# A change to a kernel

A Trainium2 kernel in Tile for eight cores. Each change is traced through the code before it is run; then its result is given, and at the end why.

## The inputs

From the reference program:

~~~python
kernel_name = 'mk_vit_tower_cls_d1_tok_img256_r4_722f26'
~~~

The reference program's inputs, by name, type and shape, before any split over the cores:

~~~text
x: bfloat16 [4, 64, 128, 64]
cls_tok: bfloat16 [1, 1, 64]
L0_tok_W: bfloat16 [64, 1152]
L0_attn_Wq: bfloat16 [64, 64]
L0_attn_bq: bfloat16 [64]
L0_attn_Wk: bfloat16 [64, 64]
L0_attn_bk: bfloat16 [64]
L0_attn_Wv: bfloat16 [64, 64]
L0_attn_bv: bfloat16 [64]
L0_attn_beta: bfloat16 [2]
L0_ffn_Wg: bfloat16 [64, 8]
L0_ffn_bg: bfloat16 [8]
L0_ffn_W1: bfloat16 [8, 64, 256]
L0_ffn_b1: bfloat16 [8, 256]
L0_ffn_W2: bfloat16 [8, 256, 64]
L0_ffn_b2: bfloat16 [8, 64]
~~~

## The kernel

This version passes the check below.

~~~python
import math
import ml_dtypes
import numpy as np
import concourse.bass as bass
import concourse.tile as tile
from concourse import mybir
BF = mybir.dt.bfloat16
F32 = mybir.dt.float32
ALU = mybir.AluOpType
ACT = mybir.ActivationFunctionType
AX = mybir.AxisListType
EPS = 1e-5
SCALES = (24.0, 720.0)
C_ID, C_AVG, C_CEN, C_I2, C_BSEL, C_END = 0, 128, 256, 320, 384, 512
LOGIT_BOUND = 60.0
def input_shard_spec():
    return {"x": (("core_a", "core_b"), None, None, None)}
def _bf(a):
    return np.ascontiguousarray(a.astype(ml_dtypes.bfloat16))
def _dft():
    c = np.zeros((36, 32))
    t = np.arange(16)
    rows = [np.cos(2 * np.pi * f * t / 16) / 4 for f in range(9)]
    rows += [-np.sin(2 * np.pi * f * t / 16) / 4 * (0 < f < 8) for f in range(9)]
    for q in range(2):
        for f in range(18):
            for jh in range(2):
                for h in range(2):
                    for j in range(4):
                        c[q * 18 + f, q * 16 + jh * 8 + j * 2 + h] = rows[f][8 * h + 4 * jh + j]
    return _bf(c)
def _consts():
    c = np.zeros((128, C_END))
    c[:, C_ID:C_ID + 128] = np.eye(128)
    c[:, C_AVG:C_AVG + 128] = np.kron(np.eye(2), np.ones((64, 64)) / 64.0)
    cen = np.eye(64) - np.ones((64, 64)) / 64.0
    c[:, C_CEN:C_CEN + 64] = np.concatenate([cen, cen], 0)
    c[:, C_I2:C_I2 + 64] = np.concatenate([np.eye(64), np.eye(64)], 0)
    for p in (65, 66):
        c[0, C_BSEL + p] = 1
    for p in (67, 68):
        c[1, C_BSEL + p] = 1
    return _bf(c)
def _trig(pos, first):
    pos = np.asarray(pos, np.float64)
    r = [np.full(pos.shape, first)]
    for T in SCALES:
        r += [np.cos(2 * np.pi * pos / T), np.sin(2 * np.pi * pos / T)]
    return np.stack(r)
def _tables():
    col = np.arange(512)
    nh, k, v = col // 256, (col // 64) % 4, col % 64
    out = []
    for half in range(2):
        own = 1 + v * 16 + half * 8 + nh * 4 + k
        oth = 1 + v * 16 + (1 - half) * 8 + nh * 4 + k
        out.append(np.concatenate([_trig(np.concatenate([own, [0], oth]), 1.0),
                                   _trig(np.concatenate([own, [0]]), 0.0)], 1))
    return _bf(np.stack(out))
def _sel():
    s = np.zeros((2, 128, 2), np.float32)
    s[0, :, 0] = 1.0
    s[1, :, 1] = 1.0
    return s
def kernel(tc: tile.TileContext, ins: dict, outs: list) -> None:
    nc = tc.nc
    out = outs[0]
    x = ins["x"]
    pe, dve, act, pool, sp = nc.tensor, nc.vector, nc.scalar, nc.gpsimd, nc.sync
    fdr = nc.inline_tensor(_dft(), name="dftc")
    cdr = nc.inline_tensor(_consts(), name="cst")
    tdr = nc.inline_tensor(_tables(), name="trig")
    sdr = nc.inline_tensor(_sel(), name="stab")
    with (
        tc.sbuf_pool(name="sb", bufs=1) as sb,
        tc.sbuf_pool(name="wk", bufs=2) as wk,
        tc.psum_pool(name="pb", bufs=2) as pb,
        tc.psum_pool(name="ps", bufs=3) as ps,
        tc.psum_pool(name="pa", bufs=1) as pa,
        tc.manual_schedule(),
    ):
        def big():
            return pb.tile([128, 1024], F32, tag="big", name="big")
        def small():
            return ps.tile([128, 512], F32, tag="small", name="small")
        def acc():
            return pa.tile([128, 512], F32, tag="acc", name="acc")
        row = lambda d: d.rearrange("(o p) -> o p", o=1)
        col = lambda d: d.rearrange("(p o) -> p o", o=1)
        act.preload_act_table_set("natural_log_exp_and_others")
        wf = sb.tile([36, 32, 64], BF, name="wf")
        dft = sb.tile([36, 32], BF, name="dft")
        cst = sb.tile([128, C_END], BF, name="cst")
        wq = sb.tile([64, 64], BF, name="wq")
        wkt = sb.tile([64, 64], BF, name="wkt")
        for q in range(2):
            act.dma_start(out=wf[q * 18:q * 18 + 18],
                          in_=ins["L0_tok_W"][q * 32:q * 32 + 32, :].rearrange("i (f c) -> f i c", c=64))
        half_s = sp.partition_id() % 2
        beta = sb.tile([2, 1], BF, name="beta")
        xt = [sb.tile([128, 8, 4, 64], BF, name=f"xt{g}") for g in range(2)]
        xh = x[0].rearrange("c (hf m jh j) v -> hf jh c m (j v)", hf=2, jh=2, j=4)
        own_src = xh[bass.ds(half_s, 1)].rearrange("a jh c m f -> (a jh) c m f")
        oth_src = xh[bass.ds(1 - half_s, 1)].rearrange("a jh c m f -> (a jh) c m f")
        def xload(g, src):
            for jh in range(2):
                sp.dma_start(out=xt[g][jh * 64:jh * 64 + 64].rearrange("p m j v -> p m (j v)"), in_=src[jh])
        w1 = sb.tile([128, 8, 256], BF, name="w1")
        w2 = sb.tile([128, 8, 2, 64], BF, name="w2")
        xn2t = sb.tile([128, 514], BF, name="xn2t")
        qt = sb.tile([128, 514], BF, name="qt")
        kt = sb.tile([128, 1026], BF, name="kt")
        warm = sb.tile([128, 512], BF, name="warm")
        dve.memset(warm[:], 0.0)
        dve.memset(kt[64:128, :], 0.0)
        dve.memset(w1[64:128].rearrange("p e h -> p (e h)"), 0.0)
        dve.memset(qt[64:128, :], 0.0)
        dve.memset(xn2t[64:128, :], 0.0)
        xload(0, own_src)
        half_row = lambda t, c0, c1: t[bass.ds(half_s, 1), :, c0:c1].rearrange("a r c -> (a r) c")
        sel = sb.tile([128, 2], F32, name="sel")
        tq = sb.tile([69, 513], BF, name="tq")
        sp.dma_start(out=sel[:], in_=half_row(sdr, 0, 2))
        sp.dma_start(out=cst[:], in_=cdr[:, :])
        xload(1, oth_src)
        sp.dma_start(out=tq[64:69, :], in_=half_row(tdr, 1025, 1538))
        sp.dma_start(out=kt[64:69, 0:1025], in_=half_row(tdr, 0, 1025))
        sp.dma_start(out=w1[0:64], in_=ins["L0_ffn_W1"][:, :, :].rearrange("e d h -> d e h"))
        sp.dma_start(out=w1[64:65].rearrange("p e h -> p (e h)"),
                     in_=ins["L0_ffn_b1"][:, :].rearrange("(o e) h -> o (e h)", o=1))
        sp.dma_start(out=w2[:].rearrange("p e c d -> p e (c d)"),
                     in_=ins["L0_ffn_W2"][:, :, :].rearrange("e (p c) d -> p e (c d)", c=2))
        padt = sb.tile([64, 64], BF, name="padt")
        blk8 = sb.tile([64, 8, 64], BF, name="blk8")
        et = [sb.tile([128, 4, 64], BF, name=f"et{g}") for g in range(2)]
        etp = [sb.tile([128, 64], BF, name=f"etp{g}") for g in range(2)]
        ut = [[sb.tile([128, 257], BF, name=f"ut{g}{nh}") for nh in range(2)] for g in range(2)]
        wvv = sb.tile([64, 64], BF, name="wvv")
        bq = sb.tile([64, 1], BF, name="bq")
        wva = sb.tile([69, 65], BF, name="wva")
        clsb = sb.tile([1, 64], BF, name="clsb")
        wg = sb.tile([65, 8], BF, name="wg")
        b2 = sb.tile([8, 64], BF, name="b2")
        pool.dma_start(out=dft[:], in_=fdr[:, :])
        pool.dma_start(out=beta[:], in_=col(ins["L0_attn_beta"][:]))
        pool.dma_start(out=wq[:], in_=ins["L0_attn_Wq"][:, :])
        pool.dma_start(out=wkt[:], in_=ins["L0_attn_Wk"][:, :])
        pool.dma_start(out=padt[:], in_=x[0, :, 127, :])
        pool.dma_start(out=blk8[:].rearrange("p j v -> p (j v)"), in_=x[0, :, 64:72, :].rearrange("c j v -> c (j v)"))
        pool.dma_start(out=bq[:], in_=col(ins["L0_attn_bq"][:]))
        pool.dma_start(out=ut[0][1][0:64, 256:257], in_=col(ins["cls_tok"][0, 0]))
        pool.dma_start(out=wvv[:], in_=ins["L0_attn_Wv"][:, :])
        halfrow = sb.tile([1, 128], BF, name="halfrow")
        eps = sb.tile([128, 1], F32, name="eps")
        mhalf = sb.tile([128, 4], F32, name="mhalf")
        auw = sb.tile([64, 66], BF, name="auw")
        onec = sb.tile([64, 1], F32, name="onec")
        dve.memset(eps[:], EPS)
        dve.memset(halfrow[:], 0.5)
        dve.memset(onec[:], 1.0)
        dve.memset(mhalf[:], -0.5)
        dve.memset(auw[:], 0.0)
        dve.memset(ut[0][0][:, 256:257], 0.0)
        dve.memset(ut[0][1][64:128, 256:257], 0.0)
        dve.memset(wva[:], 0.0)
        dve.memset(wva[64:65, 64:65], 1.0)
        pool.dma_start(out=wva[64:65, 0:64], in_=row(ins["L0_attn_bv"][:]))
        pool.dma_start(out=clsb[:], in_=ins["cls_tok"][0])
        pool.dma_start(out=wg[0:64], in_=ins["L0_ffn_Wg"][:, :])
        pool.dma_start(out=wg[64:65], in_=row(ins["L0_ffn_bg"][:]))
        pool.dma_start(out=b2[:], in_=ins["L0_ffn_b2"][:, :])
        ops = [acc()]
        def fill(n, cols=512, dst=None):
            for _ in range(n):
                pe.matmul((ops[0] if dst is None else dst)[:, 0:cols], lhsT=warm[:, 0:128], rhs=warm[:, 0:cols], start=True, stop=True,
                          skip_group_check=True)
        fill(6)
        wps = [small(), small()]
        weff = sb.tile([128, 4, 128], BF, name="weff")
        wdst = weff[:].rearrange("p j (h q i i2) -> p i2 (j h) q i", h=2, q=2, i2=2)
        for b in range(2):
            for i in range(8):
                ii = 2 * (8 * b + i)
                pe.matmul(wps[b][:, i * 32:i * 32 + 32], lhsT=wf[:, ii:ii + 2, :].rearrange("p a c -> p (a c)"),
                          rhs=dft[:], start=True, stop=True)
        fill(3)
        for b in range(2):
            wsrc = wps[b][:, 0:256].rearrange("p (i q jh t) -> p jh t q i", i=8, q=2, jh=2)
            for i2 in range(2):
                for jh in range(2):
                    d = wdst[jh * 64:jh * 64 + 64, i2, :, :, 8 * b:8 * b + 8]
                    s_ = wsrc[i2 * 64:i2 * 64 + 64, jh]
                    if b:
                        act.copy(d, s_)
                    else:
                        dve.tensor_copy(d, s_)
        sa = auw[:, 0:64]
        uq = sb.tile([128, 2], F32, name="uq")
        ausq = sb.tile([64, 66], F32, name="ausq")
        aus = sb.tile([64, 1], F32, name="aus")
        flag = sb.tile([1, 1], mybir.dt.int32, name="flag")
        dve.tensor_scalar(auw[0:2, 65:66], beta[:], math.sqrt(2.0) / 64.0, None, ALU.mult)
        def conv(g, u, part):
            for j in range(4):
                s = dict(start=(j == 0), stop=(j == 3))
                if part == 0:
                    pe.matmul(u[0][:, 0:320], lhsT=weff[:, j, :], rhs=xt[g][:, 0:5, j, :], **s)
                elif part == 1:
                    pe.matmul(u[1][:, 0:256], lhsT=weff[:, j, :], rhs=xt[g][:, 4:8, j, :], **s)
                else:
                    pe.matmul(u[1][:, 256:320], lhsT=weff[:, j, :], rhs=et[g][:, j, :], start=(j == 0), stop=False)
                    pe.matmul(u[1][:, 256:320], lhsT=weff[:, j, :], rhs=etp[g][:], start=False, stop=(j == 3))
        def tok_copy(g, u, nh, r):
            p = slice(r * 64, r * 64 + 64)
            (act.copy if nh == 0 or (g and r == 0) else dve.tensor_copy)(ut[g][nh][p, 0:256], u[nh][p, r * 64:r * 64 + 256])
        def edge(g):
            for jh in range(2):
                p = slice(jh * 64, jh * 64 + 64)
                dve.tensor_scalar(etp[g][p, :], padt[:], sel[0:64, 1 - g:2 - g], None, ALU.mult)
                dve.tensor_scalar(et[g][p].rearrange("p j v -> p (j v)"),
                                  blk8[:, jh * 4:jh * 4 + 4, :].rearrange("p j v -> p (j v)"), sel[0:64, g:g + 1], None,
                                  ALU.mult)
        W = (257, 256)
        sq = [sb.tile([128, W[g]], BF, name=f"sq{g}") for g in range(2)]
        rstd = [sb.tile([128, W[g]], F32, name=f"rstd{g}") for g in range(2)]
        K0 = (0, 513)
        def center(g, hc):
            for r in range(2):
                pe.matmul(hc[r * 64:r * 64 + 64, 0:W[g]], lhsT=cst[:, C_CEN:C_CEN + 64],
                          rhs=ut[g][r][:, 0:W[g]], start=True, stop=True)
        def square(g, hc):
            act.activation(sq[g][:], hc[:, 0:W[g]], ACT.Square)
        def rms(g, var):
            pe.matmul(var[:, 0:W[g]], lhsT=cst[:, C_AVG:C_AVG + 128], rhs=sq[g][:], start=True, stop=True)
            act.activation(rstd[g][:], var[:, 0:W[g]], ACT.Ln, bias=eps[:])
            act.activation(rstd[g][:], rstd[g][:], ACT.Exp, scale=-0.5)
        def scale(g, hc):
            dve.tensor_tensor(kt[0:64, K0[g]:K0[g] + 256], hc[0:64, 0:256], rstd[g][0:64, 0:256], ALU.mult)
            dve.tensor_tensor(kt[0:64, K0[g] + 256:K0[g] + 256 + W[g]], hc[64:128, 0:W[g]], rstd[g][64:128, :], ALU.mult)
        edge(0)
        u0 = [big(), big()]
        conv(0, u0, 0)
        conv(0, u0, 1)
        aps = small()
        pe.matmul(aps[0:64, 0:64], lhsT=wq[:], rhs=wkt[:], start=True, stop=True)
        pe.matmul(aps[0:64, 64:65], lhsT=wkt[:], rhs=bq[:], start=True, stop=True)
        conv(0, u0, 2)
        for r in range(2):
            tok_copy(0, u0, 0, r)
        dve.tensor_scalar(sa, aps[0:64, 0:64], 0.125, None, ALU.mult)
        dve.tensor_scalar(auw[:, 64:65], aps[0:64, 64:65], 1.0 / 64.0, None, ALU.mult)
        for r in range(2):
            tok_copy(0, u0, 1, r)
        act.activation(ausq[:], auw[:], ACT.Square, accum_out=aus[:])
        hc0 = small()
        center(0, hc0)
        pe.matmul(aps[0:1, 66:67], lhsT=aus[:], rhs=onec[:], start=True, stop=True)
        pe.matmul(aps[:, 65:66], lhsT=cst[0:2, C_BSEL:C_BSEL + 128], rhs=beta[:], start=True, stop=True)
        square(0, hc0)
        dve.tensor_scalar(flag[:], aps[0:1, 66:67], LOGIT_BOUND ** 2 / (3.0 * 64.0 ** 2), None, ALU.is_le)
        safe = nc.values_load(flag[0:1, 0:1], engines=[mybir.EngineType.PE, mybir.EngineType.Activation,
                                                       mybir.EngineType.DVE])
        dve.tensor_scalar(uq[0:64, 0:1], aps[0:64, 64:65], 0.125, None, ALU.mult)
        dve.tensor_copy(uq[64:69, 1:2], aps[64:69, 65:66])
        edge(1)
        var0 = small()
        rms(0, var0)
        u1 = [big(), big()]
        for part in range(3):
            conv(1, u1, part)
        wvp = ps.tile([64, 64], BF, tag="small", name="wvp")
        pe.transpose(wvp[:], wvv[:], cst[0:64, C_ID:C_ID + 64])
        dve.tensor_scalar(qt[64:69, 0:513], tq[64:69, :], uq[64:69, 1:2], None, ALU.mult)
        fill(1)
        tok_copy(1, u1, 0, 0)
        tok_copy(1, u1, 0, 1)
        tok_copy(1, u1, 1, 0)
        scale(0, hc0)
        tok_copy(1, u1, 1, 1)
        g0, g1 = small(), small()
        pe.matmul(g0[0:64, 0:256], lhsT=sa, rhs=kt[0:64, 0:256], start=True, stop=True)
        pe.matmul(g1[0:64, 0:257], lhsT=sa, rhs=kt[0:64, 256:513], start=True, stop=True)
        act.activation(qt[0:64, 0:256], g0[0:64, 0:256], ACT.Identity, bias=uq[0:64, 0:1])
        dve.tensor_copy(wva[0:64, 0:64], wvp[:])
        dve.tensor_scalar(qt[0:64, 256:513], g1[0:64, 0:257], uq[0:64, 0:1], None, ALU.add)
        hc1 = small()
        center(1, hc1)
        square(1, hc1)
        fill(1)
        def maxima():
            var = small()
            rms(1, var)
            scale(1, hc1)
            neg = sb.tile([128, 128], BF, name="neg")
            dve.tensor_scalar(neg[:], cst[:, C_ID:C_ID + 128], -1.0, None, ALU.mult)
            mxr = sb.tile([128, 4], F32, name="mxr")
            mxb = sb.tile([128, 4], BF, name="mxb")
            lastp = small()
            for k in range(4):
                s = big()
                qs = slice(k * 128, k * 128 + 128)
                pe.matmul(s[:, 0:512], lhsT=qt[:, qs], rhs=kt[:, 0:512], start=True, stop=True)
                pe.matmul(s[:, 512:1024], lhsT=qt[:, qs], rhs=kt[:, 512:1024], start=True, stop=True)
                pe.matmul(lastp[:, k:k + 1], lhsT=qt[:, qs], rhs=kt[:, 1024:1025], start=True, stop=True)
                dve.reduce_max(mxr[:, k:k + 1], s[:], AX.X)
            dve.tensor_tensor(mxb[:], mxr[:], lastp[:, 0:4], ALU.max)
            s = big()
            pe.matmul(s[0:1, 0:512], lhsT=qt[:, 512:513], rhs=kt[:, 0:512], start=True, stop=True)
            pe.matmul(s[0:1, 512:1024], lhsT=qt[:, 512:513], rhs=kt[:, 512:1024], start=True, stop=True)
            pe.matmul(lastp[0:1, 4:5], lhsT=qt[:, 512:513], rhs=kt[:, 1024:1025], start=True, stop=True)
            cmx = sb.tile([1, 1], F32, name="cmx")
            dve.reduce_max(cmx[:], s[0:1, :], AX.X)
            dve.tensor_tensor(cmx[:], cmx[:], lastp[0:1, 4:5], ALU.max)
            mrp = small()
            for k in range(4):
                pe.matmul(mrp[64:65, k * 128:k * 128 + 128], lhsT=mxb[:, k:k + 1], rhs=neg[:], start=True, stop=True)
            dve.tensor_copy(qt[64:65, 0:512], mrp[64:65, :])
            dve.tensor_scalar(qt[64:65, 512:513], cmx[:], -1.0, None, ALU.mult)
        with tc.If(safe == 0):
            maxima()
        vsb = sb.tile([128, 8, 65], BF, name="vsb")
        kcol = [j * 128 if j < 4 else j * 128 + 1 for j in range(8)]
        def values(g):
            vps = small()
            for j in range(4):
                c0 = kcol[g * 4 + j]
                pe.matmul(vps[:, j * 65:j * 65 + 65], lhsT=kt[0:69, c0:c0 + 128], rhs=wva[:], start=True, stop=True)
            dve.tensor_copy(vsb[:, g * 4:g * 4 + 4].rearrange("p j d -> p (j d)"), vps[:, 0:260])
        qv = qt[:, 0:512].rearrange("p (nh k v) -> p k nh v", nh=2, k=4)
        def scores(hf, g, parts=1):
            s = big()
            p = wk.tile([128, 4, 256], BF, name=f"p{hf}{g}", bufs=1)
            for j in range(4):
                c0 = kcol[g * 4 + j]
                pe.matmul(s[:, j * 256:j * 256 + 256], lhsT=kt[:, c0:c0 + 128], rhs=qv[:, 2 * hf:2 * hf + 2],
                          start=True, stop=True)
                if (j + 1) % (4 // parts) == 0:
                    a = j + 1 - 4 // parts
                    act.activation(p[:, a:j + 1].rearrange("p a b -> p (a b)"), s[:, a * 256:j * 256 + 256], ACT.Exp)
            return p
        def pv(hf, g, p):
            for kk in range(2):
                for j in range(4):
                    pe.matmul(ops[hf][:, kk * 65:kk * 65 + 65], lhsT=p[:, j, kk * 128:kk * 128 + 128],
                              rhs=vsb[:, g * 4 + j, :], start=(g == 0 and j == 0 and kk == 0), stop=(g == 1 and j == 3),
                              skip_group_check=True)
        ktcb = sb.tile([69, 128], BF, name="ktcb")
        pool.tensor_copy(ktcb[:], kt[0:69, 512:513].to_broadcast([69, 128]))
        half = sb.tile([128, 128], BF, name="half")
        pool.tensor_scalar(half[:], cst[:, C_ID:C_ID + 128], 0.5, None, ALU.mult)
        h2 = sb.tile([128, 5, 64], F32, name="h2")
        mine = sb.tile([128, 5, 64], BF, name="mine")
        wts = sb.tile([128, 5, 8], F32, name="wts")
        wtb = sb.tile([128, 5, 8], BF, name="wtb")
        mv = [sb.tile([128, 3, 2], F32, name=f"mv{hf}") for hf in range(2)]
        vcb = sb.tile([128, 65], BF, name="vcb")
        pc = sb.tile([128, 4], F32, name="pc")
        dg = [sb.tile([128, 128], BF, name=f"dg{k}") for k in range(4)]
        hres = sb.tile([128, 4, 64], F32, name="hres")
        def cls_key():
            cps = small()
            for k in range(4):
                for nh in range(2):
                    c0 = nh * 256 + k * 64
                    pe.matmul(cps[nh * 64:nh * 64 + 64, 65 + k:66 + k], lhsT=qt[:, c0:c0 + 64], rhs=kt[:, 512:513],
                              start=True, stop=True)
            pe.matmul(cps[:, 0:65], lhsT=ktcb[:], rhs=wva[:], start=True, stop=True)
            act.activation(pc[:], cps[:, 65:69], ACT.Exp)
            return cps
        def cls_diag(cps):
            dve.tensor_copy(vcb[:], cps[:, 0:65])
            for k in range(2):
                dve.tensor_scalar(dg[k][:], cst[:, C_ID:C_ID + 128], pc[:, k:k + 1], None, ALU.mult)
            for k in range(2, 4):
                pool.tensor_scalar(dg[k][:], cst[:, C_ID:C_ID + 128], pc[:, k:k + 1], None, ALU.mult)
        def pv_cls(hf):
            for kk in range(2):
                pe.matmul(ops[hf][:, kk * 65:kk * 65 + 65], lhsT=dg[2 * hf + kk][:], rhs=vcb[:], start=False, stop=False,
                          skip_group_check=True)
        def residual():
            hrp = small()
            for k in range(4):
                for nh in range(2):
                    pe.matmul(hrp[nh * 64:nh * 64 + 64, k * 64:k * 64 + 64], lhsT=ut[0][nh][:, k * 64:k * 64 + 64],
                              rhs=cst[:, C_I2:C_I2 + 64], start=True, stop=True)
            dve.tensor_copy(hres[:].rearrange("p k d -> p (k d)"), hrp[:, 0:256])
        pt = {}
        var1 = small()
        rms(1, var1)
        cps = cls_key()
        pt[0, 0] = scores(0, 0)
        pt[1, 0] = scores(1, 0)
        scale(1, hc1)
        values(0)
        cls_diag(cps)
        pool.memset(xn2t[64:65, :], 1.0)
        pool.memset(mv[1][:, 2, :], 1.0)
        pool.memset(mine[:, 4, :], 0.0)
        residual()
        pt[0, 1] = scores(0, 1)
        values(1)
        pv(0, 0, pt[0, 0])
        pv_cls(0)
        pt[1, 1] = scores(1, 1)
        ops.append(small())
        pv(1, 0, pt[1, 0])
        cq = small()
        for j in range(8):
            pe.matmul(cq[:, j:j + 1], lhsT=kt[0:69, kcol[j]:kcol[j] + 128], rhs=qt[0:69, 512:513], start=True, stop=True)
        pe.matmul(cq[0:1, 8:9], lhsT=kt[0:69, 512:513], rhs=qt[0:69, 512:513], start=True, stop=True)
        pq = sb.tile([128, 9], BF, name="pq")
        act.activation(pq[:, 0:8], cq[:, 0:8], ACT.Exp)
        act.activation(pq[0:1, 8:9], cq[0:1, 8:9], ACT.Exp)
        pv(0, 1, pt[0, 1])
        pv_cls(1)
        st = [sb.tile([128, 3, 6], F32, name=f"st{hf}") for hf in range(2)]
        def ln2(hf):
            rinv = sb.tile([128, 3], F32, name=f"rinv{hf}")
            ov = ops[hf][:, 0:130].rearrange("p (k d) -> p k d", k=2)
            dve.reciprocal(rinv[:, 0:2], ov[:, :, 64])
            if hf:
                dve.reciprocal(rinv[0:1, 2:3], cq[0:1, 128:129])
            for i in range(2):
                dve.scalar_tensor_tensor(h2[:, 2 * hf + i, :], ov[:, i, 0:64], rinv[:, i:i + 1], hres[:, 2 * hf + i, :],
                                         ALU.mult, ALU.add)
            if hf:
                dve.scalar_tensor_tensor(h2[0:1, 4, :], cq[0:1, 64:128], rinv[0:1, 2:3], clsb[:], ALU.mult, ALU.add)
        def ln2_stats(hf):
            part = [slice(0, 128), slice(0, 128), slice(0, 1)][0:2 + hf]
            for i, p in enumerate(part):
                dve.bn_stats(st[hf][p, i, :], h2[p, 2 * hf + i, :])
            for i, p in enumerate(part):
                dve.bn_aggr(mv[hf][p, i, :], st[hf][p, i, :])
        def ln2_rstd(hf):
            n = 2 + hf
            rs = sb.tile([128, 3], F32, name=f"rs{hf}")
            if hf == 0:
                act.activation(rs[:, 0:n], mv[hf][:, 0:n, 1], ACT.Ln, bias=eps[:])
                act.activation(rs[:, 0:n], rs[:, 0:n], ACT.Exp, scale=-0.5)
            else:
                dve.tensor_scalar(rs[:, 0:n], mv[hf][:, 0:n, 1], EPS, None, ALU.add)
                pool.tensor_tensor(rs[:, 0:n], rs[:, 0:n], mhalf[:, 0:n], ALU.pow)
            return rs
        xn2 = [[sb.tile([128, 64], BF, name=f"xn2{hf}{i}") for i in range(3)] for hf in range(2)]
        def ln2_apply(hf, rs):
            m = mv[hf]
            for i in range(2):
                dve.tensor_scalar(xn2[hf][i][:], h2[:, 2 * hf + i, :], m[:, i, 0:1], rs[:, i:i + 1],
                                  ALU.subtract, ALU.mult)
            if hf:
                dve.tensor_scalar(xn2[1][2][0:1, :], h2[0:1, 4, :], m[0:1, 2, 0:1], rs[0:1, 2:3],
                                  ALU.subtract, ALU.mult)
        def ln2_turn(hf):
            tp = ps.tile([64, 512], BF, tag="small", name="tp")
            for i in range(2):
                pe.transpose(tp[:, i * 128:i * 128 + 128], xn2[hf][i][:], cst[:, C_ID:C_ID + 128])
            if hf:
                pe.transpose(tp[:, 256:257], xn2[1][2][0:1, :], cst[0:1, C_ID:C_ID + 1])
            w = 257 if hf else 256
            return lambda: dve.tensor_copy(xn2t[0:64, hf * 256:hf * 256 + w], tp[:, 0:w])
        def gate(hf):
            n = 3 if hf else 2
            lg = small()
            if hf:
                dve.memset(lg[:, 16:24], 0.0)
            for i in range(n):
                lh = xn2t[0:65, 512:513] if i == 2 else xn2t[0:65, (2 * hf + i) * 128:(2 * hf + i + 1) * 128]
                m = 1 if i == 2 else 128
                pe.matmul(lg[0:m, i * 8:i * 8 + 8], lhsT=lh, rhs=wg[:], start=True, stop=True)
            lgv = lg[:, 0:n * 8].rearrange("p (n e) -> p n e", e=8)
            m8 = sb.tile([128, 3, 8], F32, name=f"m8{hf}")
            for i in range(n):
                dve.max(m8[:, i, :], lg[:, i * 8:i * 8 + 8])
            sm = sb.tile([128, 3], F32, name=f"sm{hf}")
            dve.tensor_tensor(sm[:, 0:n], m8[:, 0:n, 0], m8[:, 0:n, 1], ALU.add)
            dd = sb.tile([128, 3, 8], F32, name=f"dd{hf}")
            dve.scalar_tensor_tensor(dd[:, 0:n], sm[:, 0:n].unsqueeze(2).to_broadcast([128, n, 8]), -0.5, lgv,
                                     ALU.mult, ALU.add)
            mk = sb.tile([128, 3, 8], F32, name=f"mk{hf}")
            dve.tensor_tensor(mk[:, 0:n], lgv, m8[:, 0:n, 1:2].to_broadcast([128, n, 8]), ALU.is_ge)
            return dd, mk, n
        def gate_tanh(hf, dd, mk, n):
            th = sb.tile([128, 3, 8], F32, name=f"th{hf}")
            act.activation(th[:, 0:n], dd[:, 0:n], ACT.Tanh)
            dve.scalar_tensor_tensor(wts[:, 2 * hf:2 * hf + n], th[:, 0:n], 1.0, mk[:, 0:n], ALU.add, ALU.mult)
            dve.tensor_copy(wtb[:, 2 * hf:2 * hf + n], wts[:, 2 * hf:2 * hf + n])
        def gate_weights(hf):
            wp = small()
            wt = sb.tile([8, 257], BF, name=f"wt{hf}")
            for i in range(2):
                pe.matmul(wp[0:8, i * 128:i * 128 + 128], lhsT=wtb[:, 2 * hf + i, :], rhs=half[:], start=True, stop=True)
            if hf:
                pe.matmul(wp[0:8, 256:257], lhsT=wtb[0:1, 4, :], rhs=half[0:1, 0:1], start=True, stop=True)
                wcb = sb.tile([128, 8], BF, name="wcb")
                pe.matmul(wp[:, 264:272], lhsT=halfrow[:], rhs=wtb[0:1, 4, :], start=True, stop=True)
                dve.tensor_copy(wcb[:], wp[:, 264:272])
            w = 257 if hf else 256
            dve.tensor_copy(wt[:, 0:w], wp[0:8, 0:w])
            return (wt, wcb) if hf else (wt,)
        ln2(0)
        ln2_stats(0)
        rs0 = ln2_rstd(0)
        pv(1, 1, pt[1, 1])
        for j in range(8):
            pe.matmul(cq[0:1, 64:129], lhsT=pq[:, j:j + 1], rhs=vsb[:, j, :], start=(j == 0), stop=False)
        pe.matmul(cq[0:1, 64:129], lhsT=pq[0:1, 8:9], rhs=vcb[0:1, :], start=False, stop=True)
        ln2(1)
        hp0 = big()
        fill(4, dst=hp0)
        ln2_apply(0, rs0)
        ln2_turn(0)()
        ln2_stats(1)
        rs1 = ln2_rstd(1)
        class Experts:
            def __init__(self, hf):
                self.hf, self.cols = hf, slice(hf * 256, hf * 256 + 256)
                self.z = sb.tile([128, 2, 8, 64], BF, name=f"z{hf}")
                self.hb = {}
            def up(self, ep, hp=None):
                hp = big() if hp is None else hp
                for i in range(4):
                    e, c = ep * 2 + i // 2, i % 2
                    pe.matmul(hp[:, i * 256:i * 256 + 256], lhsT=w1[:, e, c::2], rhs=xn2t[:, self.cols],
                              start=True, stop=True)
                hb = wk.tile([128, 4, 256], BF, name="hb", bufs=3)
                act.activation(hb[:].rearrange("p a b -> p (a b)"), hp[:], ACT.Gelu)
                self.hb[ep] = hb
            def down(self, ep):
                hf, hb = self.hf, self.hb[ep]
                if ep == 0:
                    self.f = acc()
                y = small()
                yv = y[:, 0:256].rearrange("p (k e d) -> p k e d", k=2, e=2)
                for i in range(4):
                    e, c = ep * 2 + i // 2, i % 2
                    for kk in range(2):
                        pe.matmul(yv[:, kk, i // 2, :], lhsT=hb[:, i, kk * 128:kk * 128 + 128], rhs=w2[:, e, c, :],
                                  start=(i == 0 and kk == 0), stop=(c == 1), skip_group_check=True)
                es = slice(ep * 2, ep * 2 + 2)
                dve.tensor_tensor(self.z[:, :, es, :], yv,
                                  wts[:, 2 * hf:2 * hf + 2, es].unsqueeze(3).to_broadcast([128, 2, 2, 64]), ALU.mult)
            def fv(self):
                return self.f[:, 0:128].rearrange("p (k d) -> p k d", k=2)
            def add(self, ep):
                for e in range(ep * 2, ep * 2 + 2):
                    pe.matmul(self.fv(), lhsT=half[:], rhs=self.z[:, :, e, :], start=(e == 0), stop=(e == 5),
                              skip_group_check=True)
            def last_up(self):
                self.hl = []
                for i in range(2):
                    hp = small()
                    for c in range(2):
                        pe.matmul(hp[:, c * 256:c * 256 + 256], lhsT=w1[:, 6 + i, c::2], rhs=xn2t[:, self.cols],
                                  start=True, stop=True)
                    hb = wk.tile([128, 2, 256], BF, name="hl", bufs=4)
                    act.activation(hb[:].rearrange("p a b -> p (a b)"), hp[:], ACT.Gelu)
                    self.hl.append(hb)
            def residual(self):
                hf = self.hf
                self.r = sb.tile([128, 2, 64], F32, name=f"r{hf}")
                self.wh = sb.tile([128, 2, 8], F32, name=f"wh{hf}")
                dve.tensor_scalar(self.wh[:], wts[:, 2 * hf:2 * hf + 2, :], 0.5, None, ALU.mult)
                dve.tensor_tensor(self.r[:], self.fv(), h2[:, 2 * hf:2 * hf + 2, :], ALU.add)
            def last_down(self):
                hf = self.hf
                for i in range(2):
                    y = small()
                    for c in range(2):
                        for kk in range(2):
                            pe.matmul(y[:, kk * 64:kk * 64 + 64], lhsT=self.hl[i][:, c, kk * 128:kk * 128 + 128],
                                      rhs=w2[:, 6 + i, c, :], start=(c == 0 and kk == 0), stop=(c == 1),
                                      skip_group_check=True)
                    dst = mine[:, 2 * hf:2 * hf + 2, :] if i else self.r
                    for kk in range(2):
                        dve.scalar_tensor_tensor(dst[:, kk, :], y[:, kk * 64:kk * 64 + 64], self.wh[:, kk, 6 + i:7 + i],
                                                 self.r[:, kk, :], ALU.mult, ALU.add)
            def bias(self, wt):
                for kk in range(2):
                    pe.matmul(self.f[:, kk * 64:kk * 64 + 64], lhsT=wt[:, kk * 128:kk * 128 + 128], rhs=b2[:],
                              start=False, stop=False, skip_group_check=True)
        def cls_up():
            hp = small()
            for i in range(16):
                pe.matmul(hp[:, i:i + 1], lhsT=w1[0:65, i // 2, i % 2::2], rhs=xn2t[0:65, 512:513], start=True, stop=True)
            hcb = sb.tile([128, 16], BF, name="hcb")
            act.activation(hcb[:], hp[:, 0:16], ACT.Gelu)
            return hcb
        def cls_down(hcb, wt, wcb):
            hw = sb.tile([128, 8, 2], BF, name="hw")
            dve.tensor_tensor(hw[:], hcb[:].rearrange("p (e c) -> p e c", c=2),
                              wcb[:].unsqueeze(2).to_broadcast([128, 8, 2]), ALU.mult)
            fc = small()
            pe.matmul(fc[0:1, 0:64], lhsT=wt[:, 256:257], rhs=b2[:], start=True, stop=False)
            for i in range(16):
                e, c = i // 2, i % 2
                pe.matmul(fc[0:1, 0:64], lhsT=hw[:, e, c:c + 1], rhs=w2[:, e, c, :], start=False, stop=(i == 15))
            dve.tensor_tensor(mine[0:1, 4, :], fc[0:1, 0:64], h2[0:1, 4, :], ALU.add)
        x0, x1 = Experts(0), Experts(1)
        x0.up(0, hp0)
        gt0 = gate(0)
        x0.up(1)
        gate_tanh(0, *gt0)
        ln2_apply(1, rs1)
        x0.up(2)
        x0.down(0)
        ln2_turn(1)()
        x0.last_up()
        x0.down(1)
        gw0 = gate_weights(0)
        x1.up(0)
        x0.add(0)
        x0.bias(*gw0)
        gt1 = gate(1)
        x0.down(2)
        x0.add(1)
        x1.up(1)
        gate_tanh(1, *gt1)
        hcb = cls_up()
        x0.add(2)
        x0.residual()
        x1.up(2)
        x0.last_down()
        x1.down(0)
        gw1 = gate_weights(1)
        x1.last_up()
        x1.down(1)
        x1.add(0)
        x1.bias(gw1[0])
        cls_down(hcb, *gw1)
        x1.down(2)
        x1.add(1)
        x1.add(2)
        x1.residual()
        x1.last_down()
        every = sb.tile([128, 8, 5, 64], BF, name="every")
        with tc.collective(replica_groups=[list(range(8))], shared_outs=[every[:]], sems=1) as cc:
            (recv,) = cc.sems
            cc.remote_dma_broadcast_einops(every[:].rearrange("p r k d -> p r (k d)"),
                                           mine[:].rearrange("p k d -> p (k d)"),
                                           remote_sem=recv, repeat="R p f -> S p R f")
            cc.wait_inc(recv, 16, acquire=[every[:]])
        ov = out[:, 1:1025, :].rearrange("b (v hf nh k) d -> hf nh v b (k d)", hf=2, nh=2, k=4)
        ev = every[:, :, 0:4, :].rearrange("p (b hf) k d -> p hf b (k d)", hf=2)
        for nh in range(2):
            for hf in range(2):
                (sp if nh else act).dma_start(out=ov[hf, nh], in_=ev[nh * 64:nh * 64 + 64, hf])
        sp.dma_start(out=out[:, 0, :].rearrange("(o b) d -> o b d", o=1), in_=every[0:1, 0:8:2, 4, :])
~~~

## The check

Each version is built for the chip and then run in the instruction-level simulator with its race detector on. The run must end, and the outputs must be finite and agree with the reference within bounds. A version can fail by a data race, a semaphore race, a deadlock, NaN or inf, wrong values, a read of memory that it has not written, or a refusal by the build. The simulator fills memory that was never written with NaN and refuses most reads of bytes that still belong to an earlier tile. Tile gives a tile its slot at its first write; tiles of one tag take their slots in the order in which the code first writes them, while other ready work may be reordered; a deadlock over slots is found when the kernel is built.

## Change 1, to the kernel above

~~~diff
--- before.py
+++ after.py
@@ -404,6 +404,7 @@
         pt[1, 1] = scores(1, 1)
         ops.append(small())
         pv(1, 0, pt[1, 0])
+        pv(0, 1, pt[0, 1])
         cq = small()
         for j in range(8):
             pe.matmul(cq[:, j:j + 1], lhsT=kt[0:69, kcol[j]:kcol[j] + 128], rhs=qt[0:69, 512:513], start=True, stop=True)
@@ -411,7 +412,6 @@
         pq = sb.tile([128, 9], BF, name="pq")
         act.activation(pq[:, 0:8], cq[:, 0:8], ACT.Exp)
         act.activation(pq[0:1, 8:9], cq[0:1, 8:9], ACT.Exp)
-        pv(0, 1, pt[0, 1])
         pv_cls(1)
         st = [sb.tile([128, 3, 6], F32, name=f"st{hf}") for hf in range(2)]
         def ln2(hf):
@@ -497,25 +497,17 @@
             w = 257 if hf else 256
             dve.tensor_copy(wt[:, 0:w], wp[0:8, 0:w])
             return (wt, wcb) if hf else (wt,)
-        ln2(0)
-        ln2_stats(0)
-        rs0 = ln2_rstd(0)
-        pv(1, 1, pt[1, 1])
-        for j in range(8):
-            pe.matmul(cq[0:1, 64:129], lhsT=pq[:, j:j + 1], rhs=vsb[:, j, :], start=(j == 0), stop=False)
-        pe.matmul(cq[0:1, 64:129], lhsT=pq[0:1, 8:9], rhs=vcb[0:1, :], start=False, stop=True)
-        ln2(1)
-        hp0 = big()
-        fill(4, dst=hp0)
-        ln2_apply(0, rs0)
-        ln2_turn(0)()
-        ln2_stats(1)
-        rs1 = ln2_rstd(1)
         class Experts:
             def __init__(self, hf):
                 self.hf, self.cols = hf, slice(hf * 256, hf * 256 + 256)
                 self.z = sb.tile([128, 2, 8, 64], BF, name=f"z{hf}")
                 self.hb = {}
+                self.f = acc()
+                self.last = 5 if hf else 7
+            def fill(self, n):
+                for _ in range(n):
+                    pe.matmul(self.f[:, 128:512], lhsT=warm[:, 0:128], rhs=warm[:, 0:384], start=False, stop=False,
+                              skip_group_check=True)
             def up(self, ep, hp=None):
                 hp = big() if hp is None else hp
                 for i in range(4):
@@ -527,8 +519,6 @@
                 self.hb[ep] = hb
             def down(self, ep):
                 hf, hb = self.hf, self.hb[ep]
-                if ep == 0:
-                    self.f = acc()
                 y = small()
                 yv = y[:, 0:256].rearrange("p (k e d) -> p k e d", k=2, e=2)
                 for i in range(4):
@@ -543,17 +533,20 @@
                 return self.f[:, 0:128].rearrange("p (k d) -> p k d", k=2)
             def add(self, ep):
                 for e in range(ep * 2, ep * 2 + 2):
-                    pe.matmul(self.fv(), lhsT=half[:], rhs=self.z[:, :, e, :], start=(e == 0), stop=(e == 5),
+                    pe.matmul(self.fv(), lhsT=half[:], rhs=self.z[:, :, e, :], start=(e == 0), stop=(e == self.last),
                               skip_group_check=True)
+                if ep == 3:
+                    hf = self.hf
+                    dve.tensor_tensor(mine[:, 2 * hf:2 * hf + 2, :], self.fv(), h2[:, 2 * hf:2 * hf + 2, :], ALU.add)
             def last_up(self):
+                hp = big()
+                for i in range(4):
+                    pe.matmul(hp[:, i * 256:i * 256 + 256], lhsT=w1[:, 6 + i // 2, i % 2::2], rhs=xn2t[:, self.cols],
+                              start=True, stop=True)
                 self.hl = []
                 for i in range(2):
-                    hp = small()
-                    for c in range(2):
-                        pe.matmul(hp[:, c * 256:c * 256 + 256], lhsT=w1[:, 6 + i, c::2], rhs=xn2t[:, self.cols],
-                                  start=True, stop=True)
-                    hb = wk.tile([128, 2, 256], BF, name="hl", bufs=4)
-                    act.activation(hb[:].rearrange("p a b -> p (a b)"), hp[:], ACT.Gelu)
+                    hb = wk.tile([128, 2, 256], BF, name=f"hl{i}", bufs=1)
+                    act.activation(hb[:].rearrange("p a b -> p (a b)"), hp[:, i * 512:i * 512 + 512], ACT.Gelu)
                     self.hl.append(hb)
             def residual(self):
                 hf = self.hf
@@ -585,28 +578,51 @@
             hcb = sb.tile([128, 16], BF, name="hcb")
             act.activation(hcb[:], hp[:, 0:16], ACT.Gelu)
             return hcb
-        def cls_down(hcb, wt, wcb):
+        def cls_down(hcb, wcb):
             hw = sb.tile([128, 8, 2], BF, name="hw")
             dve.tensor_tensor(hw[:], hcb[:].rearrange("p (e c) -> p e c", c=2),
                               wcb[:].unsqueeze(2).to_broadcast([128, 8, 2]), ALU.mult)
             fc = small()
-            pe.matmul(fc[0:1, 0:64], lhsT=wt[:, 256:257], rhs=b2[:], start=True, stop=False)
-            for i in range(16):
-                e, c = i // 2, i % 2
-                pe.matmul(fc[0:1, 0:64], lhsT=hw[:, e, c:c + 1], rhs=w2[:, e, c, :], start=False, stop=(i == 15))
-            dve.tensor_tensor(mine[0:1, 4, :], fc[0:1, 0:64], h2[0:1, 4, :], ALU.add)
-        x0, x1 = Experts(0), Experts(1)
+            for e in range(8):
+                pe.matmul(fc[:, 0:2], lhsT=w2[:, e].rearrange("p c d -> p (c d)"), rhs=hw[:, e, :], start=(e == 0),
+                          stop=(e == 7))
+            vc = sb.tile([128, 1], BF, name="vc")
+            for c in range(2):
+                dve.tensor_copy(vc[c * 64:c * 64 + 64, :], fc[c * 64:c * 64 + 64, c:c + 1])
+            return vc
+        def cls_out(vc, wt):
+            fr = small()
+            pe.matmul(fr[0:1, 0:64], lhsT=wt[:, 256:257], rhs=b2[:], start=True, stop=False)
+            pe.matmul(fr[0:1, 0:64], lhsT=vc[:], rhs=cst[:, C_I2:C_I2 + 64], start=False, stop=True)
+            dve.tensor_tensor(mine[0:1, 4, :], fr[0:1, 0:64], h2[0:1, 4, :], ALU.add)
+        ln2(0)
+        ln2_stats(0)
+        rs0 = ln2_rstd(0)
+        pv(1, 1, pt[1, 1])
+        for j in range(8):
+            pe.matmul(cq[0:1, 64:129], lhsT=pq[:, j:j + 1], rhs=vsb[:, j, :], start=(j == 0), stop=False)
+        pe.matmul(cq[0:1, 64:129], lhsT=pq[0:1, 8:9], rhs=vcb[0:1, :], start=False, stop=True)
+        ln2(1)
+        x0 = Experts(0)
+        hp0 = big()
+        fill(4, dst=hp0)
+        ln2_apply(0, rs0)
+        ln2_turn(0)()
+        ln2_stats(1)
+        rs1 = ln2_rstd(1)
         x0.up(0, hp0)
         gt0 = gate(0)
         x0.up(1)
+        ln2_apply(1, rs1)
         gate_tanh(0, *gt0)
-        ln2_apply(1, rs1)
+        x0.fill(2)
         x0.up(2)
         x0.down(0)
         ln2_turn(1)()
-        x0.last_up()
+        x0.up(3)
         x0.down(1)
         gw0 = gate_weights(0)
+        x1 = Experts(1)
         x1.up(0)
         x0.add(0)
         x0.bias(*gw0)
@@ -616,17 +632,18 @@
         x1.up(1)
         gate_tanh(1, *gt1)
         hcb = cls_up()
+        x0.down(3)
         x0.add(2)
-        x0.residual()
         x1.up(2)
-        x0.last_down()
         x1.down(0)
+        x0.add(3)
         gw1 = gate_weights(1)
         x1.last_up()
         x1.down(1)
+        vc = cls_down(hcb, gw1[1])
         x1.add(0)
         x1.bias(gw1[0])
-        cls_down(hcb, *gw1)
+        cls_out(vc, gw1[0])
         x1.down(2)
         x1.add(1)
         x1.add(2)
~~~

### Trace

1. The diff, hunk by hunk.
 - `pv(0, 1, ...)` moves ahead of the `cq` matmuls (PE order; `ops[0]`, the acc bank).
 - The block from `ln2(0)` to `rs1` moves below the class definitions. `Experts.__init__` gains `self.f = acc()` and `self.last`; a method `fill` writes `self.f[:, 128:512]` with start=False.
 - `down` loses its `acc()` call.
 - `add` stops at `self.last`, and for ep 3 adds `h2` into `mine`.
 - `last_up` uses one `big` tile and the tags `hl0`/`hl1`, bufs=1.
 - `cls_down` is split: `fc[:, 0:2]`, `vc`, then `cls_out` with `fr`.
 - The schedule gains `x0.fill(2)`, `x0.up(3)`, `x0.down(3)`, `x0.add(3)`. It drops x0's `last_up`, `residual` and `last_down`, moves `ln2_apply(1)`, and creates x1 later.

2. Moved `pv(0, 1)`. It needs `pt[0, 1]` (exp issued after `scores(0, 1)`), `vsb` chunks 4 to 7 from `values(1)`, and `ops[0]`, all written earlier in the text. `pv_cls(0)` already came before it. The `cq` matmuls do not read its result. Closed: the move only reorders independent PE work.

3. Names. `ln2`, `gate` and the other helpers are defined above the moved block. The plain `fill(4, dst=hp0)` resolves to the kernel's function, since the class method is reachable only through `self`/`x0`. `hp0` is `big`, filled and then rewritten by `x0.up(0, hp0)` with start=True. Fine.

4. Slots of `hb`, bufs=3. x0.up(0), up(1), up(2) take A, B, C. `x0.down(0)` precedes `x0.up(3)`, which takes A. `x0.down(1)` precedes `x1.up(0)`, which takes B. `x0.down(2)` precedes `x1.up(1)`, which takes C. `x0.down(3)` precedes `x1.up(2)`, which takes A. Each release stands in PE order before the up whose Gelu needs it, so no cycle forms. `big` with two slots is drained by the Gelu of each up; `last_up` follows the same pattern. `hl0` and `hl1` are written once each, since only x1 calls `last_up`.

5. Slots of `small`, bufs=3. After `ln2(1)`, `ops[1]` and `cq` are done. Next come tp, lg0, y0, tp, y1, wp, lg1, y2, hp, y3, y(x1), wp, y, fc, fr, y, then the two of `last_down`. Each has its readers placed before the third later first write; `fc` is read by the two copies to `vc` before `cls_out`. No slot cycle.

6. Slots of `acc`, bufs=1. `ops[0]` is last read in `ln2(0)`. x0.f is first written not by `add(0)` but by `x0.fill(2)`, after `ln2(0)` on DVE. x1.f exists as a name early, but its first write is `x1.add(0)`, after the DVE read in `x0.add(3)`. Does PE wait on something behind itself? DVE's add waits only on PE work before it. No deadlock.

7. Arithmetic of x0. `self.last` is 7 for hf 0: e runs 0,1 (start at 0), bias, 2,3, 4,5, 6,7 with stop at 7. `down(3)` fills `z[:, :, 6:8, :]` before `add(3)`. `half` supplies 0.5 and `h2` is added once, as `residual` did. `mine[:, 0:2, :]` is written once. For x1, `self.last` is 5 and `last_down` still supplies experts 6 and 7 with `wh`. `last_up` for i=0..3 writes columns i*256 for expert 6+i//2, and each Gelu reads 512 columns as [2, 256]. The values agree.

8. CLS. `fc[c'*64+d, c]` sums w2[p, e, c', d]*hw[p, e, c] over p and e. The copies take rows c*64..c*64+63 at column c, the wanted diagonal. `cls_out` multiplies by `C_I2`, which sums both halves: out [1, 64], K=128. The bias term opens the group with K=8. Rounding `vc` to bf16 is a small error. `vc` is fully written by both copies before the read. Operands are legal: each copy has one PSUM input and matching partitions.

9. Now `x0.fill(2)`: `pe.matmul(self.f[:, 128:512], ..., start=False, stop=False`. Which written-bits does it find? The bank last held `ops[0]`. `pv(0, 0)` opens with start at g=0, j=0, kk=0, clearing the whole 2 KiB bank. It then writes `kk * 65:kk * 65 + 65`, that is columns 0..64 and 65..129, on all 128 partitions. So bits are set for 0..129 and clear for 130..511. VectorE reads in `ln2(0)` do not alter bits, and no start=True reaches this bank before the fill, since `fill(4, dst=hp0)` goes to another bank.

10. The Trainium skill's PSUM page states that a matmul without first_mm adds where the bit is set and overwrites where it is clear. Hence columns 130..511 are overwritten with zeros, while 128 and 129 are accumulated. Column 128 is `ops[0]` column 63 of kk=1 and column 129 its denominator. The accumulation takes its old operand from bytes that x0.f has never written and that still hold `ops[0]`. Does any line reset those two columns first? x0.f's only earlier line is `self.f = acc()`, which writes nothing. Nothing closes it.

11. Would the value matter? `fv()` covers 0..127 and `add(0)` has start at e == 0, so the finite stale sums never reach an output. The remaining harm is the read itself: the simulator follows the written-bits and refuses a read of an earlier tile's bytes. Whether it counts the accumulate's old operand as such a read is not printed. By the stated rules it is one.

12. Remaining orders. `ln2_apply(1, rs1)` before `gate_tanh(0)` only makes DVE wait for Pool's pow earlier, and Pool does not wait on that tanh. `ln2_turn(1)` still follows the apply. `cls_down` uses `gw1[1]`, built before it.

13. Weighing: slots, values, shapes and CLS algebra close. The one unclosed place is the first write of x0.f, an accumulating matmul overlapping columns 128 and 129 whose bits are left set by `ops[0]`. It occurs on every schedule. The forecast is a refused read of another tile's data, with the doubt that the accumulate may not be checked as a read.

Verdict before the run: it reads memory that it has not written, or goes out of bounds (chance of passing: 38 in 100).

### Result

The version read memory that it had not written, or went out of bounds.

~~~text
concourse.bass_interp.WorkerFailure: Worker process crashed during simulation: 1 (exit code 1), 2 (exit code 1), 3 (exit code 1), 4 (exit code 1), 5 (exit code 1), 6 (exit code 1), 7 (exit code 1), 8 (exit code 1)
Worker 1 raised RuntimeError: Attempt to read data for psum tensor acc_557 (id: 34) accessed memory that's potentially conflicting with
- acc_192 (line 87, id: 1)
(The other workers' errors are in this exception's `raised`, and on stderr.)
~~~

## Trying a fix

Steps 9 to 11 found this fault: `acc_557` is `x0.f` and `acc_192` is `ops[0]`. Columns 128 and 129 add onto `ops[0]`'s bytes. The repair tried is to make the first write clear those bits; `start=True` does so, and the only call precedes `add(0)`.

~~~diff
--- before.py
+++ after.py
@@ -507,5 +507,5 @@
             def fill(self, n):
                 for _ in range(n):
-                    pe.matmul(self.f[:, 128:512], lhsT=warm[:, 0:128], rhs=warm[:, 0:384], start=False, stop=False,
+                    pe.matmul(self.f[:, 128:512], lhsT=warm[:, 0:128], rhs=warm[:, 0:384], start=True, stop=True,
                               skip_group_check=True)
             def up(self, ep, hp=None):
~~~

Each fill now clears the bank's written-bits and overwrites columns 128 to 511, so no old operand is taken. The risk of `start=True` is clearing an open sum, but `x0.fill(2)` runs before `x0.add(0)`, whose first matmul starts its own group, and x1 never calls `fill`. `ops[0]` has been read by `ln2(0)`. Slots and counts stay unchanged. A later fault hidden by the crash, in the split CLS path for instance, is the remaining doubt. Chance of passing: 91 in 100.

The patched version passed the check.

The run confirms that the message went with `start=True` in `fill`, and that nothing it hid fails the check; the patched version was not run on a chip. `stop=True`, changed in the same line, was not tested alone. The patch cures the fault, since the fill no longer takes an old operand. It gives up a `fill` that can stand inside an open sum: called between `x0.add(0)` and `x0.add(3)`, it would clear that sum's bits.

## Why change 1 failed

By the Trainium skill's PSUM page, a matmul without first_mm adds where the written-bit is set, and reads by VectorE leave the bits alone. A new tile in an old slot inherits them, so where nothing else has written the new tile first, its first matmul must start a group or stay on columns whose bits are clear.

Before the change the first write of `x0.f` was `add(0)`, which starts at `e == 0`.

Only the checker objects: `warm` is zero, `fv()` covers columns 0..127, and `add(0)` restarts the bank, so columns 128 and 129 never reach an output.

The trace in hindsight. Steps 9 and 10 decided it, and they hold: the bits left set on columns 0..129, the fill over 128..511, and the overlap of two columns. Step 11 left open whether an accumulate's old operand counts as a read; the refused read settles that it does, and step 13's doubt falls with it. Step 11's remark that the sums never reach an output also holds. The trace named no second fault, and the pass of the patched version shows none.

To carry over. When a matmul with start=False is made the first write of a PSUM tile that reuses a slot, work out which columns of the quadrants it writes were left with their bits set by the previous tile. Any overlap makes the matmul read the earlier tile's data, even if the product is zero and the columns are never used.
